# Per-slot arrival semaphores, one tensor for the last tiles, a wrapped tensor-engine main loop and a rewritten exact fp32 fallback

A Trainium2 kernel in raw Bass, reviewed for correctness before it was run.

## The reference

~~~python
import numpy as np
import jax
import jax.numpy as jnp
def _softmax(x, axis=-1):
    return jax.nn.softmax(x, axis=axis)
def _gelu(x):
    return jax.nn.gelu(x, approximate=True)
def _silu(x):
    return jax.nn.silu(x)
def _sigmoid(x):
    return jax.nn.sigmoid(x)
def _layernorm(x, axis=-1, eps=1e-05):
    m = jnp.mean(x, axis=axis, keepdims=True)
    v = jnp.var(x, axis=axis, keepdims=True)
    return (x - m) / jnp.sqrt(v + eps)
def _scatter_add(tgt, idx, src, axis=0):
    return tgt.at[idx].add(src)
def _segment_sum(src, seg, n):
    return jax.ops.segment_sum(src, seg, n)
kernel_name = 'mk_rec_standalone_d1_rec_r8_a2f685'
def setup_inputs(seed: int=0):
    np.random.seed(seed)
    _w = jnp.asarray
    def _rec_inputs():
        import jax
        import jax.numpy as jnp
        _rk = jax.random.key(seed)
        r_entity_idxs = jax.random.bernoulli(jax.random.fold_in(_rk, 1), 0.5, (1024, 12500)).astype(jnp.float32)
        return r_entity_idxs
    r_entity_idxs = _rec_inputs()
    def _L0_rec_setup():
        import jax, jax.numpy as jnp
        import numpy as np
        BATCH = 256
        N_ENTITIES = 12500
        LATENT = 128
        key = jax.random.key(seed)
        k1, k2 = jax.random.split(key)
        entity_idxs = jax.random.randint(k1, (BATCH, N_ENTITIES), 0, 2).astype(jnp.float32)
        W = jax.random.normal(k2, (LATENT, N_ENTITIES), dtype=jnp.float32) * (1.0 / np.sqrt(N_ENTITIES))
        return {'entity_idxs': entity_idxs, 'W': W}
    _L0_rec_all = _L0_rec_setup()
    _L0_rec_in = {k: v for k, v in _L0_rec_all.items() if k in ('W',)}
    del _L0_rec_all
    return {'r_entity_idxs': r_entity_idxs, 'L0_rec_W': _L0_rec_in['W']}
def reference(r_entity_idxs, L0_rec_W):
    import jax
    import jax.numpy as jnp
    def _L0_rec_ref(entity_idxs, W):
        import jax, jax.numpy as jnp
        import numpy as np
        BATCH = 256
        N_ENTITIES = 12500
        LATENT = 128
        entities = jnp.einsum('be,le->bl', entity_idxs, W)
        s = jnp.sum(entity_idxs, axis=1)
        s_safe = jnp.where(s != 0, s, 1.0)
        scale = jnp.where(s != 0, 1.0 / s_safe, 1.0)
        return entities * scale[:, None]
    y = _L0_rec_ref(r_entity_idxs, L0_rec_W)
    return y
_drawn_inputs = setup_inputs
def setup_inputs(seed=0):
    import zlib
    import numpy as np
    out = dict(_drawn_inputs(seed))
    spreads = {}
    factors = {}
    for name, (base, spread) in spreads.items():
        noise = np.random.default_rng([zlib.crc32(name.encode()), seed]).standard_normal(out[name].shape)
        drawn = base * np.exp(spread * noise) if base else spread * noise
        out[name] = jnp.asarray(drawn.astype(out[name].dtype))
    for name, factor in factors.items():
        out[name] = (out[name] * factor).astype(out[name].dtype)
    return out
~~~

## The kernel before

This version passed the check below.

~~~python
from contextlib import ExitStack
import concourse.bass as bass
from concourse import mybir
F32 = mybir.dt.float32
BF16 = mybir.dt.bfloat16
U16 = mybir.dt.uint16
I32 = mybir.dt.int32
ALU = mybir.AluOpType
ACT = mybir.ActivationFunctionType
AX = mybir.AxisListType
P = 128
LOW, TOP = 0, 1
PARTS = 3
UNIT = 3
SLOTS = 6
RING = SLOTS * UNIT
ROUNDS = 5
UNITS = ROUNDS * SLOTS
LOOP = UNITS * UNIT
PIECES = (3, 3, 4, 4, 4,
          4, 4, 4, 3, 3,
          4, 4, 4, 3, 3,
          3, 3, 3, 3, 2, 2, 2,
          2, 2, 2, 2, 2, 2, 2, 1, 1, 1, 1)
LAST = 6
FINAL = ((0, 2, 0, 6), (2, 4, 0, 6), (4, 6, 0, 6), (6, 7, 0, 6), (7, 8, 0, 4), (7, 8, 4, 6))
PAIRS = ((0, 2), (2, 4), (4, 6), (6, 7), (7, 8))
ALONE = LAST - UNIT
KEPT = 4
def edges(short, B, L):
    shapes = [(P, B + (1 + UNIT + ALONE) * L), (short, B + L)]
    shapes += [(P, (j1 - j0) * (b1 - b0) * P) for b0, b1, j0, j1 in FINAL]
    at, table = 0, []
    for rows, cols in shapes:
        table.append((at, rows, cols))
        at += rows * cols
    return table
def rec_kernel(nc, loop, ends, out, E):
    B, L = out.shape
    BANKS = B // P
    ROW = B + L
    short = E - (1 + LOOP + LAST) * P
    table = edges(short, B, L)
    ONES = PARTS * L
    N = ONES + 1
    NF = len(FINAL)
    CHECKS = 2 + UNITS + NF
    FIRST_TILE = [sum(PIECES[:k]) for k in range(len(PIECES))]
    assert 0 < short <= P and N < 512 and sum(PIECES) == LOOP and SLOTS % 2 == 0
    assert all(a % RING + n <= RING for a, n in zip(FIRST_TILE, PIECES))
    def edge(k):
        at, rows, cols = table[k]
        return ends[at:at + rows * cols].rearrange("(p f) -> p f", p=rows)
    def piece(k):
        at = FIRST_TILE[k] * P * ROW
        return loop[at:at + PIECES[k] * P * ROW].rearrange("(p j f) -> p j f", p=P, j=PIECES[k])
    with ExitStack() as ctx:
        def sb(name, shape, dt):
            return ctx.enter_context(nc.sbuf_tensor(name, shape, dt))
        def sem(name):
            return ctx.enter_context(nc.semaphore(name))
        xw = sb("xw", [P, RING, ROW], F32)
        xw_head = sb("xw_head", [P, B + (1 + UNIT + ALONE) * L], F32)
        xw_short = sb("xw_short", [P, ROW], F32)
        x_final = [sb(f"x_final{k}", [P, (j1 - j0) * (b1 - b0) * P], F32) for k, (b0, b1, j0, j1) in enumerate(FINAL)]
        w_rest = sb("w_rest", [P, 4, UNIT * L], F32)
        parts_head = sb("parts_head", [P, 1, N], BF16)
        parts_short = sb("parts_short", [P, 1, N], BF16)
        parts = sb("parts", [P, SLOTS, UNIT, N], BF16)
        parts_alone = sb("parts_alone", [P, ALONE, N], BF16)
        low_max = sb("low_max", [P, 2 * CHECKS], F32)
        act_out = sb("act_out", [P, 2, UNIT * B // 2], BF16)
        any_low = sb("any_low", [P, 1], BF16)
        one = sb("one", [P, 1], BF16)
        inexact = sb("inexact", [1, 1], I32)
        row_sum = sb("row_sum", [P, BANKS, 3], F32)
        y_sum = sb("y_sum", [P, BANKS, L], F32)
        y = sb("y", [P, BANKS, L], F32)
        kept = sb("kept", [P, KEPT, ROW + 1], F32)
        w_full_last = sb("w_full_last", [P, ALONE, L + 1], F32)
        acc = ctx.enter_context(nc.psum_tensor("acc", [P, BANKS, 512], F32))
        def half(words, dt, h):
            return words.bitcast(dt).rearrange("p j (f h) -> p j f h", h=2)[:, :, :, h]
        def top(words):
            return half(words, BF16, TOP)
        def low(words):
            return half(words, U16, LOW)
        def tiles(words, n):
            return words.rearrange("p (j f) -> p j f", j=n)
        def unit_x(s, c0=0, c1=B):
            return xw[:, s * UNIT:(s + 1) * UNIT, c0:c1]
        def unit_w(s):
            return xw[:, s * UNIT:(s + 1) * UNIT, B:ROW]
        head_in = sem("head_in")
        short_in = sem("short_in")
        piece_in = [sem(f"piece_in_{k}") for k in range(len(PIECES))]
        landed = sem("landed")
        final_in = [sem(f"final_in_{k}") for k in range(NF)]
        ones_set = sem("ones_set")
        rest_done = sem("rest_done")
        top_parts_done = sem("top_parts_done")
        lo_done = sem("lo_done")
        products_done = sem("products_done")
        dve_checked = sem("dve_checked")
        act_checked = sem("act_checked")
        bank_full = sem("bank_full")
        sum_step = sem("sum_step")
        inverse_done = sem("inverse_done")
        y_summed = sem("y_summed")
        y_ready = sem("y_ready")
        y_last_ready = sem("y_last_ready")
        y_out = sem("y_out")
        low_known = sem("low_known")
        low_summed = sem("low_summed")
        path_known = sem("path_known")
        full_in = sem("full_in")
        full_last_in = sem("full_last_in")
        full_used = sem("full_used")
        full_bank = sem("full_bank")
        full_step = sem("full_step")
        full_ready = sem("full_ready")
        full_out = sem("full_out")
        block = ctx.enter_context(nc.Block())
        HEAD_SPLIT, UNIT_0_SPLIT, SHORT_SPLIT, ALONE_SPLIT = 1, 2, 3, 4
        def unit_split(u):
            return u + 4
        HEAD_REST, UNIT_0_REST, SHORT_REST, ALONE_REST = 2, 0, 2, 3
        w_head = xw_head[:, B:ROW]
        w_unit_0 = xw_head[:, ROW:ROW + UNIT * L]
        w_alone = xw_head[:, ROW + UNIT * L:]
        def used(u):
            return u + 7
        out_pairs = out.rearrange("(p b) l -> p b l", b=BANKS)
        def dve_share(k):
            return x_final[k].shape[1] // 4
        @block.gpsimd
        def _(pool):
            nc.gpsimd.memset(parts_head[:, :, ONES:N], 1.0)
            nc.gpsimd.memset(parts_short[:, :, ONES:N], 1.0)
            nc.gpsimd.memset(parts[:, :, :, ONES:N], 1.0)
            nc.gpsimd.memset(parts_alone[:, :, ONES:N], 1.0)
            nc.gpsimd.memset(kept[:, :, ROW:ROW + 1], 1.0)
            nc.gpsimd.memset(w_full_last[:, :, L:L + 1], 1.0)
            nc.gpsimd.memset(one[:, :], 1.0)
            nc.gpsimd.memset(low_max[:, :], 0.0).then_inc(ones_set, 1)
            for k, n in enumerate(PIECES):
                pool.wait_ge(piece_in[k], 16)
                pool.sem_inc(landed, n)
        @block.sync
        def _(sp):
            sp.dma_start(xw_head[:, :], edge(0)).then_inc(head_in, 16)
            sp.dma_start(xw_short[0:short, :], edge(1)).then_inc(short_in, 16)
            for k, n in enumerate(PIECES):
                last_unit = (FIRST_TILE[k] + n - 1) // UNIT
                if last_unit >= SLOTS:
                    sp.wait_ge(products_done, used(last_unit - SLOTS))
                    sp.wait_ge(dve_checked, used(last_unit - SLOTS))
                    sp.wait_ge(act_checked, used(last_unit - SLOTS))
                j = FIRST_TILE[k] % RING
                sp.dma_start(xw[:, j:j + n, :], piece(k)).then_inc(piece_in[k], 16)
            for k in range(NF):
                sp.dma_start(x_final[k][:, :], edge(2 + k)).then_inc(final_in[k], 16)
            for b0, b1 in PAIRS:
                if b1 < BANKS:
                    sp.wait_ge(y_ready, b1)
                else:
                    sp.wait_ge(y_last_ready, 1)
                sp.dma_start(out_pairs[:, b0:b1, :], y[:, b0:b1, :]).then_inc(y_out, 16)
            def wait_out():
                sp.wait_ge(y_out, 16 * len(PAIRS))
            sp.wait_ge(path_known, 1)
            with sp.If(sp.value_load(inexact[0:1, 0:1], min_val=0, max_val=1) != 0):
                head_w = tiles(edge(0)[:, B:], 1 + UNIT + ALONE)
                sp.dma_start(w_full_last[:, :, 0:L], head_w[:, 1 + UNIT:, :]).then_inc(full_last_in, 16)
                sp.dma_start(kept[:, 1:1 + UNIT, B:ROW], head_w[:, 1:1 + UNIT, :]).then_inc(full_in, 16)
                sp.dma_start(kept[0:short, 0, 0:ROW], edge(1)).then_inc(full_in, 16)
                sp.wait_ge(full_used, 1)
                sp.dma_start(kept[:, 0, 0:ROW], edge(0)[:, 0:ROW]).then_inc(full_in, 16)
                for k, n in enumerate(PIECES):
                    for j in range(n):
                        t = FIRST_TILE[k] + j
                        sp.wait_ge(full_used, t + 2)
                        sp.dma_start(kept[:, t % KEPT, 0:ROW], piece(k)[:, j, :]).then_inc(full_in, 16)
                wait_out()
                sp.wait_ge(full_ready, BANKS)
                sp.dma_start(out_pairs, y[:, :, :]).then_inc(full_out, 16)
                sp.wait_ge(full_out, 16)
            wait_out()
        @block.scalar
        def _(act):
            def split(words, parts, n, buf, count, rows=P):
                nc.scalar.activation(parts[0:rows, :, 0:L], top(words), ACT.Copy)
                act.wait_ge(rest_done, count)
                rest = top(tiles(w_rest[0:rows, buf, 0:n * L], n))
                nc.scalar.activation(parts[0:rows, :, L:2 * L], rest, ACT.Copy).then_inc(top_parts_done, 1)
            def low_sum(words, col, buf, rows=P):
                n, f = words.shape[1:]
                return nc.scalar.activation(tiles(act_out[0:rows, buf, 0:n * f], n), low(words), ACT.Copy,
                                            accum_out=low_max[0:rows, bass.ds(CHECKS + col, 1)])
            act.wait_ge(head_in, 16)
            split(tiles(w_head, 1), parts_head, 1, HEAD_REST, HEAD_SPLIT)
            split(tiles(w_unit_0, UNIT), parts[:, 0, :, :], UNIT, UNIT_0_REST, UNIT_0_SPLIT)
            act.wait_ge(short_in, 16)
            split(tiles(xw_short[0:short, B:ROW], 1), parts_short, 1, SHORT_REST, SHORT_SPLIT, rows=short)
            split(tiles(w_alone, ALONE), parts_alone, ALONE, ALONE_REST, ALONE_SPLIT)
            act.wait_ge(ones_set, 1)
            low_sum(tiles(xw_head[:, B // 2:B], 1), 0, 1).then_inc(act_checked, 5)
            low_sum(tiles(xw_short[0:short, B // 2:B], 1), 1, 0, rows=short).then_inc(act_checked, 1)
            with act.Fori(0, ROUNDS) as i:
                for s in range(SLOTS):
                    u = SLOTS * i + s
                    act.wait_ge(landed, UNIT * u + UNIT)
                    act.wait_ge(products_done, used(u + 1 - SLOTS))
                    split(unit_w(s), parts[:, (s + 1) % SLOTS, :, :], UNIT, (s + 1) % 2, unit_split(u + 1))
                    act.wait_ge(act_checked, used(u - 2))
                    low_sum(unit_x(s, B // 2), u + 2, (s + 1) % 2).then_inc(act_checked, 1)
            def check(k):
                act.wait_ge(final_in[k], 16)
                act.wait_ge(act_checked, used(UNITS + k - 2))
                low_sum(tiles(x_final[k][:, dve_share(k):], 1), 2 + UNITS + k, (k + 1) % 2).then_inc(act_checked, 1)
            def scale(pair):
                act.wait_ge(inverse_done, pair + 1)
                act.wait_ge(y_summed, pair + 1)
                for b in range(*PAIRS[pair]):
                    nc.scalar.activation(y[:, b, :], y_sum[:, b, :], ACT.Copy,
                                         scale=row_sum[:, b, 2:3]).then_inc(y_ready, 1)
            check(0)
            check(1)
            scale(0)
            check(2)
            scale(1)
            check(3)
            check(4)
            scale(2)
            check(5)
            scale(3)
        @block.vector
        def _(dve):
            def rest(words, n, buf, rows=P):
                nc.vector.tensor_tensor(tiles(w_rest[0:rows, buf, 0:n * L], n), words, top(words),
                                        ALU.subtract).then_inc(rest_done, 1)
            def lo(parts, n, buf, count, rows=P):
                dve.wait_ge(rest_done, count)
                words = tiles(w_rest[0:rows, buf, 0:n * L], n)
                nc.vector.tensor_tensor(parts[0:rows, :, 2 * L:3 * L], words, top(words),
                                        ALU.subtract).then_inc(lo_done, 1)
            def low_largest(words, col, rows=P):
                return nc.vector.tensor_reduce(low_max[0:rows, bass.ds(col, 1)], low(words), AX.XY, ALU.max)
            dve.wait_ge(head_in, 16)
            rest(tiles(w_head, 1), 1, HEAD_REST)
            lo(parts_head, 1, HEAD_REST, HEAD_SPLIT)
            rest(tiles(w_unit_0, UNIT), UNIT, UNIT_0_REST)
            lo(parts[:, 0, :, :], UNIT, UNIT_0_REST, UNIT_0_SPLIT)
            dve.wait_ge(short_in, 16)
            dve.wait_ge(top_parts_done, HEAD_SPLIT)
            rest(tiles(xw_short[0:short, B:ROW], 1), 1, SHORT_REST, rows=short)
            lo(parts_short, 1, SHORT_REST, SHORT_SPLIT, rows=short)
            rest(tiles(w_alone, ALONE), ALONE, ALONE_REST)
            lo(parts_alone, ALONE, ALONE_REST, ALONE_SPLIT)
            dve.wait_ge(ones_set, 1)
            low_largest(tiles(xw_head[:, 0:B // 2], 1), 0).then_inc(dve_checked, 5)
            low_largest(tiles(xw_short[0:short, 0:B // 2], 1), 1, rows=short).then_inc(dve_checked, 1)
            with dve.Fori(0, ROUNDS) as i:
                for s in range(SLOTS):
                    u = SLOTS * i + s
                    dve.wait_ge(landed, UNIT * u + UNIT)
                    dve.wait_ge(top_parts_done, unit_split(u - 1))
                    rest(unit_w(s), UNIT, (s + 1) % 2)
                    dve.wait_ge(products_done, used(u + 1 - SLOTS))
                    lo(parts[:, (s + 1) % SLOTS, :, :], UNIT, (s + 1) % 2, unit_split(u + 1))
                    low_largest(unit_x(s, 0, B // 2), u + 2).then_inc(dve_checked, 1)
            def check(k):
                dve.wait_ge(final_in[k], 16)
                low_largest(tiles(x_final[k][:, 0:dve_share(k)], 1), 2 + UNITS + k).then_inc(dve_checked, 1)
            def row_sum_is_zero(b0, b1, col):
                return nc.vector.tensor_scalar(row_sum[:, b0:b1, 0], acc[:, b0:b1, col], 0.0, None, ALU.is_equal)
            def safe_row_sum(b0, b1, col):
                return nc.vector.tensor_tensor(row_sum[:, b0:b1, 1], acc[:, b0:b1, col], row_sum[:, b0:b1, 0], ALU.add)
            def inverse_row_sum(b0, b1):
                return nc.vector.reciprocal(row_sum[:, b0:b1, 2], row_sum[:, b0:b1, 1])
            def add_parts(b0, b1):
                return nc.vector.tensor_reduce(y_sum[:, b0:b1, :],
                                               acc[:, b0:b1, 0:ONES].rearrange("p b (k l) -> p b l k", k=PARTS),
                                               AX.X, ALU.add)
            def finish(pair):
                b0, b1 = PAIRS[pair]
                dve.wait_ge(bank_full, pair + 1)
                row_sum_is_zero(b0, b1, ONES).then_inc(sum_step, 1)
                add_parts(b0, b1).then_inc(y_summed, 1)
                dve.wait_ge(sum_step, 2 * pair + 1)
                safe_row_sum(b0, b1, ONES).then_inc(sum_step, 1)
                dve.wait_ge(sum_step, 2 * pair + 2)
                inverse_row_sum(b0, b1).then_inc(inverse_done, 1)
            check(0)
            check(1)
            finish(0)
            check(2)
            finish(1)
            check(3)
            check(4)
            finish(2)
            check(5)
            finish(3)
            finish(4)
            dve.wait_ge(inverse_done, len(PAIRS))
            dve.wait_ge(y_summed, len(PAIRS))
            nc.vector.tensor_scalar(y[:, BANKS - 1, :], y_sum[:, BANKS - 1, :], row_sum[:, BANKS - 1, 2:3], None,
                                    ALU.mult).then_inc(y_last_ready, 1)
            dve.wait_ge(act_checked, used(UNITS - 1 + NF))
            dve.wait_ge(dve_checked, used(UNITS - 1 + NF))
            nc.vector.tensor_reduce(any_low[:, :], low_max[:, :], AX.X, ALU.max).then_inc(low_known, 1)
            dve.wait_ge(low_summed, 1)
            nc.vector.tensor_scalar(inexact[0:1, 0:1], acc[0:1, 0, N:N + 1], 0.0, None,
                                    ALU.is_gt).then_inc(path_known, 1)
            dve.wait_ge(path_known, 1)
            with dve.If(dve.value_load(inexact[0:1, 0:1], min_val=0, max_val=1) != 0):
                dve.wait_ge(y_out, 16 * len(PAIRS))
                dve.wait_ge(full_bank, BANKS)
                row_sum_is_zero(0, BANKS, L).then_inc(full_step, 1)
                dve.wait_ge(full_step, 1)
                safe_row_sum(0, BANKS, L).then_inc(full_step, 1)
                dve.wait_ge(full_step, 2)
                inverse_row_sum(0, BANKS).then_inc(full_step, 1)
                dve.wait_ge(full_step, 3)
                for b in range(BANKS):
                    nc.vector.tensor_scalar(y[:, b, :], acc[:, b, 0:L], row_sum[:, b, 2:3], None,
                                            ALU.mult).then_inc(full_ready, 1)
        @block.tensor
        def _(pe):
            def product(b, x, parts, first=False, last=False):
                return nc.tensor.matmul(acc[:, b, 0:N], x, parts, start=first, stop=last)
            def multiply(x, parts, first=False):
                for b in range(BANKS):
                    mm = product(b, x[:, b * P:(b + 1) * P], parts, first)
                return mm
            def wait_split(count):
                pe.wait_ge(top_parts_done, count)
                pe.wait_ge(lo_done, count)
            pe.wait_ge(ones_set, 1)
            pe.wait_ge(head_in, 16)
            wait_split(HEAD_SPLIT)
            multiply(top(tiles(xw_head[:, 0:B], 1))[:, 0, :], parts_head[:, 0, :], first=True).then_inc(products_done, 5)
            pe.wait_ge(short_in, 16)
            wait_split(SHORT_SPLIT)
            multiply(top(tiles(xw_short[0:short, 0:B], 1))[:, 0, :],
                     parts_short[0:short, 0, :]).then_inc(products_done, 1)
            with pe.Fori(0, ROUNDS) as i:
                for s in range(SLOTS):
                    wait_split(unit_split(SLOTS * i + s))
                    for j in range(UNIT):
                        pe.wait_ge(landed, RING * i + UNIT * s + j + 1)
                        mm = multiply(top(unit_x(s))[:, j, :], parts[:, s, j, :])
                    mm.then_inc(products_done, 1)
            def last_tiles(k, weights, product, split_count=None):
                b0, b1, j0, j1 = FINAL[k]
                x = tiles(x_final[k][:, :], j1 - j0)
                for b in range(b0, b1):
                    for j in range(j0, j1):
                        if split_count and k == b == 0 and j == ALONE:
                            wait_split(split_count)
                        mm = product(b, x, j - j0, (b - b0) * P, weights(j), j == LAST - 1)
                    if j1 == LAST:
                        yield b, mm
            def last_parts(j):
                return parts_alone[:, j, :] if j < ALONE else parts[:, 0, j - ALONE, :]
            def last_product(b, x, j, c, parts, last):
                return product(b, top(x)[:, j, c:c + P], parts, last=last)
            for k in range(NF):
                pe.wait_ge(final_in[k], 16)
                for b, mm in last_tiles(k, last_parts, last_product, unit_split(UNITS)):
                    if b == FINAL[k][1] - 1:
                        mm.then_inc(bank_full, 1)
            pe.wait_ge(low_known, 1)
            nc.tensor.matmul(acc[0:1, 0, N:N + 1], any_low[:, :], one[:, :], start=True,
                             stop=True).then_inc(low_summed, 1)
            pe.wait_ge(path_known, 1)
            with pe.If(pe.value_load(inexact[0:1, 0:1], min_val=0, max_val=1) != 0):
                def product_full(b, x, w, first=False, last=False):
                    return nc.tensor.matmul(acc[:, b, 0:L + 1], x, w, start=first, stop=last)
                def multiply_kept(x, w):
                    for b in range(BANKS):
                        mm = product_full(b, kept[:, x % KEPT, b * P:(b + 1) * P], kept[:, w % KEPT, B:ROW + 1])
                    mm.then_inc(full_used, 1)
                pe.wait_ge(full_in, 32)
                for b in range(BANKS):
                    mm = product_full(b, kept[0:short, 0, b * P:(b + 1) * P], kept[0:short, 0, B:ROW + 1], first=True)
                mm.then_inc(full_used, 1)
                pe.wait_ge(full_in, 48)
                multiply_kept(0, 0)
                with pe.Fori(0, LOOP // KEPT) as i:
                    for j in range(KEPT):
                        pe.wait_ge(full_in, 16 * KEPT * i + 16 * (j + 4))
                        multiply_kept(j, j - UNIT)
                for t in range(LOOP // KEPT * KEPT, LOOP):
                    pe.wait_ge(full_in, 16 * (t + 4))
                    multiply_kept(t, t - UNIT)
                pe.wait_ge(full_last_in, 16)
                def last_full(j):
                    return w_full_last[:, j, :] if j < ALONE else kept[:, (LOOP + j - ALONE - UNIT) % KEPT, B:ROW + 1]
                def last_product_full(b, x, j, c, w, last):
                    return product_full(b, x[:, j, c:c + P], w, last=last)
                for k in range(NF):
                    for b, mm in last_tiles(k, last_full, last_product_full):
                        mm.then_inc(full_bank, 1)
def kernel(r_entity_idxs, L0_rec_W):
    import numpy as np
    import concourse.bacc as bacc
    from concourse.bass_utils import run_bass_kernel_spmd
    x, w = np.asarray(r_entity_idxs), np.asarray(L0_rec_W)
    (B, E), L = x.shape, w.shape[0]
    x_t = x.reshape(P, B // P, E).transpose(2, 1, 0).reshape(E, B)
    w_t = w.T
    short = E - (1 + LOOP + LAST) * P
    x_tiles = x_t[short:].reshape(-1, P, B)
    w_tiles = w_t[short:].reshape(-1, P, L)
    def side_by_side(*groups):
        return np.concatenate([tile for group in groups for tile in group], axis=1)
    head_x, x_tiles = x_tiles[0], x_tiles[1:]
    head_w, w_tiles, last_w = w_tiles[0], w_tiles[1:], w_tiles[-LAST:]
    w_later = np.concatenate([w_tiles[UNIT:LOOP], last_w[ALONE:]])
    loop, at = [], 0
    for n in PIECES:
        loop.append(np.concatenate([x_tiles[at:at + n], w_later[at:at + n]], axis=2).transpose(1, 0, 2))
        at += n
    ends = [side_by_side([head_x, head_w], w_tiles[:UNIT], last_w[:ALONE]), np.concatenate([x_t[:short], w_t[:short]], axis=1)]
    for b0, b1, j0, j1 in FINAL:
        ends.append(side_by_side(x_tiles[at + j0:at + j1, :, b0 * P:b1 * P]))
    nc = bacc.Bacc("TRN2", target_bir_lowering=False, num_devices=1)
    arrays = {"loop": np.concatenate([part.reshape(-1) for part in loop]),
              "ends": np.concatenate([part.reshape(-1) for part in ends])}
    loop_t = nc.dram_tensor("loop", arrays["loop"].shape, F32, kind="ExternalInput").ap()
    ends_t = nc.dram_tensor("ends", arrays["ends"].shape, F32, kind="ExternalInput").ap()
    out = nc.dram_tensor("out", (B, L), F32, kind="ExternalOutput").ap()
    rec_kernel(nc, loop_t, ends_t, out, E)
    result = run_bass_kernel_spmd(nc, [arrays], core_ids=[0])
    return result.results[0]["out"]
~~~

## The change

The change makes the kernel smaller and finer grained. Each ring slot gets its own arrival semaphore, counted per round. The last six tiles land bank by bank in a single `x_final` tensor. The tensor engine's main part sits in a two-trip loop whose first trip skips the body, so the code is passed over once before it is run. The exact fp32 fallback drops its `kept` ring, reuses the finished `xw` space for all weights plus one row tile, and becomes register-indexed loops in place of unrolled code.

~~~diff
--- before.py
+++ after.py
@@ -1,5 +1,6 @@
 from contextlib import ExitStack
+from itertools import groupby
 import concourse.bass as bass
 from concourse import mybir
 F32 = mybir.dt.float32
 BF16 = mybir.dt.bfloat16
@@ -20,17 +21,17 @@
 PIECES = (3, 3, 4, 4, 4,
           4, 4, 4, 3, 3,
           4, 4, 4, 3, 3,
           3, 3, 3, 3, 2, 2, 2,
-          2, 2, 2, 2, 2, 2, 2, 1, 1, 1, 1)
+          2, 2, 2, 2, 2, 1, 1, 1, 1, 1, 1, 1, 1)
 LAST = 6
-FINAL = ((0, 2, 0, 6), (2, 4, 0, 6), (4, 6, 0, 6), (6, 7, 0, 6), (7, 8, 0, 4), (7, 8, 4, 6))
+FINAL = tuple((b, 0, LAST) for b in range(7)) + ((7, 0, 4), (7, 4, LAST))
+CHECKED = ((0, 2), (2, 4), (4, 6), (6, 7), (7, 8), (8, 9))
 PAIRS = ((0, 2), (2, 4), (4, 6), (6, 7), (7, 8))
 ALONE = LAST - UNIT
-KEPT = 4
 def edges(short, B, L):
     shapes = [(P, B + (1 + UNIT + ALONE) * L), (short, B + L)]
-    shapes += [(P, (j1 - j0) * (b1 - b0) * P) for b0, b1, j0, j1 in FINAL]
+    shapes += [(P, (j1 - j0) * P) for _, j0, j1 in FINAL]
     at, table = 0, []
     for rows, cols in shapes:
         table.append((at, rows, cols))
         at += rows * cols
@@ -42,10 +43,10 @@
     short = E - (1 + LOOP + LAST) * P
     table = edges(short, B, L)
     ONES = PARTS * L
     N = ONES + 1
-    NF = len(FINAL)
-    CHECKS = 2 + UNITS + NF
+    NF, NC = len(FINAL), len(CHECKED)
+    CHECKS = 2 + UNITS + NC
     FIRST_TILE = [sum(PIECES[:k]) for k in range(len(PIECES))]
     assert 0 < short <= P and N < 512 and sum(PIECES) == LOOP and SLOTS % 2 == 0
     assert all(a % RING + n <= RING for a, n in zip(FIRST_TILE, PIECES))
     def edge(k):
@@ -61,9 +62,9 @@
             return ctx.enter_context(nc.semaphore(name))
         xw = sb("xw", [P, RING, ROW], F32)
         xw_head = sb("xw_head", [P, B + (1 + UNIT + ALONE) * L], F32)
         xw_short = sb("xw_short", [P, ROW], F32)
-        x_final = [sb(f"x_final{k}", [P, (j1 - j0) * (b1 - b0) * P], F32) for k, (b0, b1, j0, j1) in enumerate(FINAL)]
+        x_final = sb("x_final", [P, BANKS, LAST, P], F32)
         w_rest = sb("w_rest", [P, 4, UNIT * L], F32)
         parts_head = sb("parts_head", [P, 1, N], BF16)
         parts_short = sb("parts_short", [P, 1, N], BF16)
         parts = sb("parts", [P, SLOTS, UNIT, N], BF16)
@@ -75,10 +76,8 @@
         inexact = sb("inexact", [1, 1], I32)
         row_sum = sb("row_sum", [P, BANKS, 3], F32)
         y_sum = sb("y_sum", [P, BANKS, L], F32)
         y = sb("y", [P, BANKS, L], F32)
-        kept = sb("kept", [P, KEPT, ROW + 1], F32)
-        w_full_last = sb("w_full_last", [P, ALONE, L + 1], F32)
         acc = ctx.enter_context(nc.psum_tensor("acc", [P, BANKS, 512], F32))
         def half(words, dt, h):
             return words.bitcast(dt).rearrange("p j (f h) -> p j f h", h=2)[:, :, :, h]
         def top(words):
@@ -90,12 +89,16 @@
         def unit_x(s, c0=0, c1=B):
             return xw[:, s * UNIT:(s + 1) * UNIT, c0:c1]
         def unit_w(s):
             return xw[:, s * UNIT:(s + 1) * UNIT, B:ROW]
+        WHOLE = 1 + LOOP + LAST
+        room = xw.rearrange("p r f -> p (r f)")
+        w_full = tiles(room[:, 0:(WHOLE + 1) * (L + 1)], WHOLE + 1)
+        x_full = room[:, (WHOLE + 1) * (L + 1):(WHOLE + 1) * (L + 1) + B]
         head_in = sem("head_in")
         short_in = sem("short_in")
         piece_in = [sem(f"piece_in_{k}") for k in range(len(PIECES))]
-        landed = sem("landed")
+        slot_in = [sem(f"slot_in_{j}") for j in range(RING)]
         final_in = [sem(f"final_in_{k}") for k in range(NF)]
         ones_set = sem("ones_set")
         rest_done = sem("rest_done")
         top_parts_done = sem("top_parts_done")
@@ -112,10 +115,11 @@
         y_out = sem("y_out")
         low_known = sem("low_known")
         low_summed = sem("low_summed")
         path_known = sem("path_known")
-        full_in = sem("full_in")
-        full_last_in = sem("full_last_in")
+        full_ones_set = sem("full_ones_set")
+        full_w_in = sem("full_w_in")
+        full_x_in = sem("full_x_in")
         full_used = sem("full_used")
         full_bank = sem("full_bank")
         full_step = sem("full_step")
         full_ready = sem("full_ready")
@@ -130,23 +134,26 @@
         w_alone = xw_head[:, ROW + UNIT * L:]
         def used(u):
             return u + 7
         out_pairs = out.rearrange("(p b) l -> p b l", b=BANKS)
-        def dve_share(k):
-            return x_final[k].shape[1] // 4
+        def last_words(c):
+            (b, j, _), (b1, _, j1) = FINAL[CHECKED[c][0]], FINAL[CHECKED[c][1] - 1]
+            words = x_final.rearrange("p b j f -> p (b j f)")
+            return words[:, (b * LAST + j) * P:(b1 * LAST + j1) * P]
+        def dve_share(c):
+            return last_words(c).shape[1] // 4
         @block.gpsimd
         def _(pool):
             nc.gpsimd.memset(parts_head[:, :, ONES:N], 1.0)
             nc.gpsimd.memset(parts_short[:, :, ONES:N], 1.0)
             nc.gpsimd.memset(parts[:, :, :, ONES:N], 1.0)
             nc.gpsimd.memset(parts_alone[:, :, ONES:N], 1.0)
-            nc.gpsimd.memset(kept[:, :, ROW:ROW + 1], 1.0)
-            nc.gpsimd.memset(w_full_last[:, :, L:L + 1], 1.0)
             nc.gpsimd.memset(one[:, :], 1.0)
             nc.gpsimd.memset(low_max[:, :], 0.0).then_inc(ones_set, 1)
             for k, n in enumerate(PIECES):
                 pool.wait_ge(piece_in[k], 16)
-                pool.sem_inc(landed, n)
+                for j in range(n):
+                    pool.sem_inc(slot_in[FIRST_TILE[k] % RING + j], 1)
         @block.sync
         def _(sp):
             sp.dma_start(xw_head[:, :], edge(0)).then_inc(head_in, 16)
             sp.dma_start(xw_short[0:short, :], edge(1)).then_inc(short_in, 16)
@@ -157,10 +164,10 @@
                     sp.wait_ge(dve_checked, used(last_unit - SLOTS))
                     sp.wait_ge(act_checked, used(last_unit - SLOTS))
                 j = FIRST_TILE[k] % RING
                 sp.dma_start(xw[:, j:j + n, :], piece(k)).then_inc(piece_in[k], 16)
-            for k in range(NF):
-                sp.dma_start(x_final[k][:, :], edge(2 + k)).then_inc(final_in[k], 16)
+            for k, (b, j0, j1) in enumerate(FINAL):
+                sp.dma_start(x_final[:, b, j0:j1, :], tiles(edge(2 + k), j1 - j0)).then_inc(final_in[k], 16)
             for b0, b1 in PAIRS:
                 if b1 < BANKS:
                     sp.wait_ge(y_ready, b1)
                 else:
@@ -170,18 +177,31 @@
                 sp.wait_ge(y_out, 16 * len(PAIRS))
             sp.wait_ge(path_known, 1)
             with sp.If(sp.value_load(inexact[0:1, 0:1], min_val=0, max_val=1) != 0):
                 head_w = tiles(edge(0)[:, B:], 1 + UNIT + ALONE)
-                sp.dma_start(w_full_last[:, :, 0:L], head_w[:, 1 + UNIT:, :]).then_inc(full_last_in, 16)
-                sp.dma_start(kept[:, 1:1 + UNIT, B:ROW], head_w[:, 1:1 + UNIT, :]).then_inc(full_in, 16)
-                sp.dma_start(kept[0:short, 0, 0:ROW], edge(1)).then_inc(full_in, 16)
-                sp.wait_ge(full_used, 1)
-                sp.dma_start(kept[:, 0, 0:ROW], edge(0)[:, 0:ROW]).then_inc(full_in, 16)
+                def load_w(first, n, source, rows=P):
+                    sp.dma_start(w_full[0:rows, first:first + n, 0:L], source).then_inc(full_w_in, 16)
+                load_w(WHOLE, 1, tiles(edge(1)[:, B:], 1), rows=short)
+                load_w(0, 1 + UNIT, head_w[:, 0:1 + UNIT, :])
+                load_w(1 + LOOP, ALONE, head_w[:, 1 + UNIT:, :])
                 for k, n in enumerate(PIECES):
-                    for j in range(n):
-                        t = FIRST_TILE[k] + j
-                        sp.wait_ge(full_used, t + 2)
-                        sp.dma_start(kept[:, t % KEPT, 0:ROW], piece(k)[:, j, :]).then_inc(full_in, 16)
+                    ahead = UNIT if FIRST_TILE[k] < LOOP - UNIT else LAST
+                    load_w(1 + FIRST_TILE[k] + ahead, n, piece(k)[:, :, B:ROW])
+                def load_x(t, source):
+                    sp.wait_ge(full_used, t + 1)
+                    sp.dma_start(tiles(x_full, BANKS), source).then_inc(full_x_in, 16)
+                load_x(0, tiles(edge(0)[:, 0:B], BANKS))
+                t = 1
+                for n, same in groupby(PIECES):
+                    count = len(list(same))
+                    rows = loop[(t - 1) * P * ROW:(t - 1 + count * n) * P * ROW].rearrange(
+                        "(k p j b f) -> k j p b f", k=count, p=P, j=n, f=P)
+                    with sp.Fori(0, count) as k:
+                        with sp.Fori(0, n) as j:
+                            load_x(n * k + j + t, rows[k, j, :, 0:BANKS, :])
+                    t += count * n
+                with sp.Fori(0, LAST) as j:
+                    load_x(j + t, x_final[:, :, j, :])
                 wait_out()
                 sp.wait_ge(full_ready, BANKS)
                 sp.dma_start(out_pairs, y[:, :, :]).then_inc(full_out, 16)
                 sp.wait_ge(full_out, 16)
@@ -208,17 +228,19 @@
             low_sum(tiles(xw_short[0:short, B // 2:B], 1), 1, 0, rows=short).then_inc(act_checked, 1)
             with act.Fori(0, ROUNDS) as i:
                 for s in range(SLOTS):
                     u = SLOTS * i + s
-                    act.wait_ge(landed, UNIT * u + UNIT)
+                    act.wait_ge(slot_in[UNIT * s + UNIT - 1], i + 1)
                     act.wait_ge(products_done, used(u + 1 - SLOTS))
                     split(unit_w(s), parts[:, (s + 1) % SLOTS, :, :], UNIT, (s + 1) % 2, unit_split(u + 1))
                     act.wait_ge(act_checked, used(u - 2))
                     low_sum(unit_x(s, B // 2), u + 2, (s + 1) % 2).then_inc(act_checked, 1)
-            def check(k):
-                act.wait_ge(final_in[k], 16)
-                act.wait_ge(act_checked, used(UNITS + k - 2))
-                low_sum(tiles(x_final[k][:, dve_share(k):], 1), 2 + UNITS + k, (k + 1) % 2).then_inc(act_checked, 1)
+            def check(c):
+                for k in range(*CHECKED[c]):
+                    act.wait_ge(final_in[k], 16)
+                act.wait_ge(act_checked, used(UNITS + c - 2))
+                low_sum(tiles(last_words(c)[:, dve_share(c):], 1), 2 + UNITS + c,
+                        (c + 1) % 2).then_inc(act_checked, 1)
             def scale(pair):
                 act.wait_ge(inverse_done, pair + 1)
                 act.wait_ge(y_summed, pair + 1)
                 for b in range(*PAIRS[pair]):
@@ -262,17 +284,18 @@
             low_largest(tiles(xw_short[0:short, 0:B // 2], 1), 1, rows=short).then_inc(dve_checked, 1)
             with dve.Fori(0, ROUNDS) as i:
                 for s in range(SLOTS):
                     u = SLOTS * i + s
-                    dve.wait_ge(landed, UNIT * u + UNIT)
+                    dve.wait_ge(slot_in[UNIT * s + UNIT - 1], i + 1)
                     dve.wait_ge(top_parts_done, unit_split(u - 1))
                     rest(unit_w(s), UNIT, (s + 1) % 2)
                     dve.wait_ge(products_done, used(u + 1 - SLOTS))
                     lo(parts[:, (s + 1) % SLOTS, :, :], UNIT, (s + 1) % 2, unit_split(u + 1))
                     low_largest(unit_x(s, 0, B // 2), u + 2).then_inc(dve_checked, 1)
-            def check(k):
-                dve.wait_ge(final_in[k], 16)
-                low_largest(tiles(x_final[k][:, 0:dve_share(k)], 1), 2 + UNITS + k).then_inc(dve_checked, 1)
+            def check(c):
+                for k in range(*CHECKED[c]):
+                    dve.wait_ge(final_in[k], 16)
+                low_largest(tiles(last_words(c)[:, 0:dve_share(c)], 1), 2 + UNITS + c).then_inc(dve_checked, 1)
             def row_sum_is_zero(b0, b1, col):
                 return nc.vector.tensor_scalar(row_sum[:, b0:b1, 0], acc[:, b0:b1, col], 0.0, None, ALU.is_equal)
             def safe_row_sum(b0, b1, col):
                 return nc.vector.tensor_tensor(row_sum[:, b0:b1, 1], acc[:, b0:b1, col], row_sum[:, b0:b1, 0], ALU.add)
@@ -305,18 +328,19 @@
             dve.wait_ge(inverse_done, len(PAIRS))
             dve.wait_ge(y_summed, len(PAIRS))
             nc.vector.tensor_scalar(y[:, BANKS - 1, :], y_sum[:, BANKS - 1, :], row_sum[:, BANKS - 1, 2:3], None,
                                     ALU.mult).then_inc(y_last_ready, 1)
-            dve.wait_ge(act_checked, used(UNITS - 1 + NF))
-            dve.wait_ge(dve_checked, used(UNITS - 1 + NF))
+            dve.wait_ge(act_checked, used(UNITS - 1 + NC))
+            dve.wait_ge(dve_checked, used(UNITS - 1 + NC))
             nc.vector.tensor_reduce(any_low[:, :], low_max[:, :], AX.X, ALU.max).then_inc(low_known, 1)
             dve.wait_ge(low_summed, 1)
             nc.vector.tensor_scalar(inexact[0:1, 0:1], acc[0:1, 0, N:N + 1], 0.0, None,
                                     ALU.is_gt).then_inc(path_known, 1)
             dve.wait_ge(path_known, 1)
             with dve.If(dve.value_load(inexact[0:1, 0:1], min_val=0, max_val=1) != 0):
+                nc.vector.memset(w_full[:, :, L:L + 1], 1.0).then_inc(full_ones_set, 1)
                 dve.wait_ge(y_out, 16 * len(PAIRS))
-                dve.wait_ge(full_bank, BANKS)
+                dve.wait_ge(full_bank, 1)
                 row_sum_is_zero(0, BANKS, L).then_inc(full_step, 1)
                 dve.wait_ge(full_step, 1)
                 safe_row_sum(0, BANKS, L).then_inc(full_step, 1)
                 dve.wait_ge(full_step, 2)
@@ -335,74 +359,57 @@
                 return mm
             def wait_split(count):
                 pe.wait_ge(top_parts_done, count)
                 pe.wait_ge(lo_done, count)
-            pe.wait_ge(ones_set, 1)
-            pe.wait_ge(head_in, 16)
-            wait_split(HEAD_SPLIT)
-            multiply(top(tiles(xw_head[:, 0:B], 1))[:, 0, :], parts_head[:, 0, :], first=True).then_inc(products_done, 5)
-            pe.wait_ge(short_in, 16)
-            wait_split(SHORT_SPLIT)
-            multiply(top(tiles(xw_short[0:short, 0:B], 1))[:, 0, :],
-                     parts_short[0:short, 0, :]).then_inc(products_done, 1)
-            with pe.Fori(0, ROUNDS) as i:
-                for s in range(SLOTS):
-                    wait_split(unit_split(SLOTS * i + s))
-                    for j in range(UNIT):
-                        pe.wait_ge(landed, RING * i + UNIT * s + j + 1)
-                        mm = multiply(top(unit_x(s))[:, j, :], parts[:, s, j, :])
-                    mm.then_inc(products_done, 1)
-            def last_tiles(k, weights, product, split_count=None):
-                b0, b1, j0, j1 = FINAL[k]
-                x = tiles(x_final[k][:, :], j1 - j0)
-                for b in range(b0, b1):
-                    for j in range(j0, j1):
-                        if split_count and k == b == 0 and j == ALONE:
-                            wait_split(split_count)
-                        mm = product(b, x, j - j0, (b - b0) * P, weights(j), j == LAST - 1)
-                    if j1 == LAST:
-                        yield b, mm
+            with pe.Fori(0, 2) as turn:
+                with pe.If(turn != 0):
+                    pe.wait_ge(ones_set, 1)
+                    pe.wait_ge(head_in, 16)
+                    wait_split(HEAD_SPLIT)
+                    multiply(top(tiles(xw_head[:, 0:B], 1))[:, 0, :], parts_head[:, 0, :], first=True).then_inc(products_done, 5)
+                    pe.wait_ge(short_in, 16)
+                    wait_split(SHORT_SPLIT)
+                    multiply(top(tiles(xw_short[0:short, 0:B], 1))[:, 0, :],
+                             parts_short[0:short, 0, :]).then_inc(products_done, 1)
+                    with pe.Fori(0, ROUNDS) as i:
+                        for s in range(SLOTS):
+                            wait_split(unit_split(SLOTS * i + s))
+                            for j in range(UNIT):
+                                pe.wait_ge(slot_in[UNIT * s + j], i + 1)
+                                mm = multiply(top(unit_x(s))[:, j, :], parts[:, s, j, :])
+                            mm.then_inc(products_done, 1)
             def last_parts(j):
                 return parts_alone[:, j, :] if j < ALONE else parts[:, 0, j - ALONE, :]
-            def last_product(b, x, j, c, parts, last):
-                return product(b, top(x)[:, j, c:c + P], parts, last=last)
-            for k in range(NF):
+            for k, (b, j0, j1) in enumerate(FINAL):
                 pe.wait_ge(final_in[k], 16)
-                for b, mm in last_tiles(k, last_parts, last_product, unit_split(UNITS)):
-                    if b == FINAL[k][1] - 1:
-                        mm.then_inc(bank_full, 1)
+                for j in range(j0, j1):
+                    if k == 0 and j == ALONE:
+                        wait_split(unit_split(UNITS))
+                    x = half(x_final[:, b, j:j + 1, :], BF16, TOP)[:, 0, :]
+                    mm = product(b, x, last_parts(j), last=j == LAST - 1)
+                if j1 == LAST and any(b + 1 == end for _, end in PAIRS):
+                    mm.then_inc(bank_full, 1)
             pe.wait_ge(low_known, 1)
             nc.tensor.matmul(acc[0:1, 0, N:N + 1], any_low[:, :], one[:, :], start=True,
                              stop=True).then_inc(low_summed, 1)
             pe.wait_ge(path_known, 1)
             with pe.If(pe.value_load(inexact[0:1, 0:1], min_val=0, max_val=1) != 0):
                 def product_full(b, x, w, first=False, last=False):
                     return nc.tensor.matmul(acc[:, b, 0:L + 1], x, w, start=first, stop=last)
-                def multiply_kept(x, w):
+                def multiply_full(w, last=False):
                     for b in range(BANKS):
-                        mm = product_full(b, kept[:, x % KEPT, b * P:(b + 1) * P], kept[:, w % KEPT, B:ROW + 1])
-                    mm.then_inc(full_used, 1)
-                pe.wait_ge(full_in, 32)
+                        mm = product_full(b, x_full[:, b * P:(b + 1) * P], w, last=last)
+                    return mm
+                pe.wait_ge(full_ones_set, 1)
+                pe.wait_ge(full_w_in, 16 * (3 + len(PIECES)))
                 for b in range(BANKS):
-                    mm = product_full(b, kept[0:short, 0, b * P:(b + 1) * P], kept[0:short, 0, B:ROW + 1], first=True)
+                    mm = product_full(b, xw_short[0:short, b * P:(b + 1) * P], w_full[0:short, WHOLE, :], first=True)
                 mm.then_inc(full_used, 1)
-                pe.wait_ge(full_in, 48)
-                multiply_kept(0, 0)
-                with pe.Fori(0, LOOP // KEPT) as i:
-                    for j in range(KEPT):
-                        pe.wait_ge(full_in, 16 * KEPT * i + 16 * (j + 4))
-                        multiply_kept(j, j - UNIT)
-                for t in range(LOOP // KEPT * KEPT, LOOP):
-                    pe.wait_ge(full_in, 16 * (t + 4))
-                    multiply_kept(t, t - UNIT)
-                pe.wait_ge(full_last_in, 16)
-                def last_full(j):
-                    return w_full_last[:, j, :] if j < ALONE else kept[:, (LOOP + j - ALONE - UNIT) % KEPT, B:ROW + 1]
-                def last_product_full(b, x, j, c, w, last):
-                    return product_full(b, x[:, j, c:c + P], w, last=last)
-                for k in range(NF):
-                    for b, mm in last_tiles(k, last_full, last_product_full):
-                        mm.then_inc(full_bank, 1)
+                with pe.Fori(0, WHOLE - 1) as t:
+                    pe.wait_ge(full_x_in, 16 * t + 16)
+                    multiply_full(w_full[:, t, :]).then_inc(full_used, 1)
+                pe.wait_ge(full_x_in, 16 * WHOLE)
+                multiply_full(w_full[:, WHOLE - 1, :], last=True).then_inc(full_bank, 1)
 def kernel(r_entity_idxs, L0_rec_W):
     import numpy as np
     import concourse.bacc as bacc
     from concourse.bass_utils import run_bass_kernel_spmd
@@ -422,10 +429,10 @@
     for n in PIECES:
         loop.append(np.concatenate([x_tiles[at:at + n], w_later[at:at + n]], axis=2).transpose(1, 0, 2))
         at += n
     ends = [side_by_side([head_x, head_w], w_tiles[:UNIT], last_w[:ALONE]), np.concatenate([x_t[:short], w_t[:short]], axis=1)]
-    for b0, b1, j0, j1 in FINAL:
-        ends.append(side_by_side(x_tiles[at + j0:at + j1, :, b0 * P:b1 * P]))
+    for b, j0, j1 in FINAL:
+        ends.append(side_by_side(x_tiles[at + j0:at + j1, :, b * P:(b + 1) * P]))
     nc = bacc.Bacc("TRN2", target_bir_lowering=False, num_devices=1)
     arrays = {"loop": np.concatenate([part.reshape(-1) for part in loop]),
               "ends": np.concatenate([part.reshape(-1) for part in ends])}
     loop_t = nc.dram_tensor("loop", arrays["loop"].shape, F32, kind="ExternalInput").ap()
~~~

## The check

The check is the build for the chip, then a run in the instruction-level simulator with its race detector on. The run must end, and the outputs must be finite and agree with the reference within bounds. The ways it can end:

A. it passes
B. a data race: two accesses to the same memory (SBUF, PSUM or DRAM) that nothing orders, a PSUM bank conflict among them
C. a semaphore race: a wait that different increments can meet, or an increment or clear that is not ordered with a wait and can change what the wait sees
D. deadlock or hang: instructions wait on each other for ever, whether the build finds the cycle, the simulator stops, or the run times out
E. NaN or inf turns up in an output or on the way
F. wrong values: finite, but they differ from the reference by more than the check allows
G. a read of memory that was never written or still holds another tile's data, or an access out of bounds
H. the build refuses the kernel: no space, an operand or instruction that the hardware rules do not allow, or a check of the builder such as low-precision accumulation
I. the chip stops the program with an error

## The review, before the run

Sizes: B=1024, L=128, BANKS=8, ROW=1152, LOOP=90, LAST=6, short=84, N=385. The new `PIECES` has 35 entries. Its last round is 5·2+8·1=18, so the sum is 90 and no piece crosses the ring end.

**Arrival semaphores.** Only Pool increments `slot_in`, once per slot per round, after `pool.wait_ge(piece_in[k], 16)`. The DMA page of the Trainium skill says that only the full 16 means the data has landed. ACT and DVE wait only on `slot_in[UNIT * s + UNIT - 1]` for `i + 1`. Pool works through pieces in order, so that increment follows the waits for the unit's earlier slots. PE waits on each slot. A slot's next increment needs a DMA that SP holds behind `products_done`, `dve_checked` and `act_checked` at `used(last_unit - SLOTS)`. A slot therefore cannot run a round ahead of a reader. Five increments meet waits of 1 to 5.

**Two-trip loop.** On `turn` 0 the `pe.If(turn != 0)` body is skipped, with no wait and no increment. On `turn` 1 everything runs once. `products_done` gets 5+1+30=36=`used(29)`, as before. `first=True` executes once per bank. A loop inside a conditional was already built in the old fallback; a conditional on a loop value is new.

**Last tiles.** `edges` and the host both use (P, (j1-j0)·P) per `FINAL` entry, j-major, matching `x_final[:, b, j0:j1, :]`. PE waits `final_in[k]` for each entry. `bank_full` is raised for b=1, 3, 5, 6 and 7, and b=7 only on the entry with `j1 == LAST`. That is five increments for five `finish` calls. PE completes in order, so bank 0 is done when bank 1 signals. DVE reads banks PE has left, so there is no new bank overlap.

**Checks.** `last_words` gives 1536, 1536, 1536, 768, 512 and 256 words, covering 48·128 exactly. Each `check(c)` waits for every `final_in` in its range. ACT's largest share is 1152, inside the 1536 columns of `act_out`. CHECKS=38 and `low_max` has 76 columns, with the highest index 75. `act_checked` and `dve_checked` reach 6+30+6=42=`used(UNITS - 1 + NC)`.

**Low-half test.** Its `start=True` matmul in bank 0 clears written-bits, not data (PSUM page of the Trainium skill). It waits for `low_known`, after bank 0 was read.

**Fallback.** The inputs are exact 0 or 1, so the low halves are zero, `inexact` is 0, and this code is built but not run.
- Space: 98·129+1024=13666 words of 20736 in `xw`, which is finished by then.
- Weights: tiles 0–3 and 91–93 come from the head. Pieces go to 1+first+3, and the single-tile pieces 87–89 go to 94–96. The short tile is index 97. No piece straddles 87.
- Counts: 38 weight loads against `16 * (3 + len(PIECES))`. `load_x(t)` waits `full_used >= t + 1`, and PE supplies 1+96=97 for t=96. The last wait is 16·97.
- Ones: the memset writes column L, the DMAs write 0:L, and PE waits on both.
- Row view: ROW=9·128, so `0:BANKS` selects the x part. The group offsets follow `t`.

**Space and names.** SBUF falls because `kept` and `w_full_last` go; the total is roughly 160 KB per partition. There are about 93 semaphores; of the 256 on the core some are reserved. `groupby` is imported, and `tiles` is defined before `room` uses it.

**Numerics.** The main path has the same products, the same per-bank tile order and the same row-sum handling. Nothing is read unwritten: `low_max` is zeroed before `ones_set`.

The place deserving least trust is the register-addressed code: `rows[k, j, :, 0:BANKS, :]`, `x_final[:, :, j, :]` as a DMA source, `w_full[:, t, :]` as an fp32 matmul operand, and `pe.If(turn != 0)`. Only the build can object to the first three. The earlier version already used register-valued offsets through `bass.ds` and register-valued waits, so support is likely.

Chances: A 82%, B 4%, C 3%, D 3%, E 1%, F 2%, G 1%, H 4%, I 0%.

Forecast: A

## The result

The version passed the check. It also gave the right result on a Trainium2 chip.

## Why

The version passed the check, and the chip gave the right result. For the code that ran, the orderings below explain why. No run with a part left out is shown, so the share of each place is read from the code.

**Slot semaphores.** Pool is the only engine that raises `slot_in`. It does so after `pool.wait_ge(piece_in[k], 16)`, with `pool.sem_inc(slot_in[FIRST_TILE[k] % RING + j], 1)`. The 90 loop tiles over 18 slots give each slot five increments, which meet waits of `i + 1` from 1 to 5.

ACT and DVE name only the unit's last slot, in `slot_in[UNIT * s + UNIT - 1]`. This is enough because Pool takes the pieces in order, so it has already waited for the unit's two earlier slots. Had the DMAs raised `slot_in` directly, the last slot's count would not in general show that the others had landed. The DMA page of the Trainium skill says that completion is not first-in-first-out, even for one issuing engine.

**Reuse of the ring.** Before a piece overwrites a slot, SP waits on `products_done`, `dve_checked` and `act_checked` at `used(last_unit - SLOTS)`. Tile 82, the first of the single-tile pieces, lies in unit 27, so the wait is `used(21)` = 28. PE reaches that with 5 + 1 + 22 increments, the last for unit 21. The finer pieces change `last_unit`, and the formula follows.

**The two-trip loop.** `with pe.If(turn != 0):` lets the body run on the second trip only. `products_done` then ends at 5 + 1 + 30 = 36 = `used(29)`. Were the body to run on both trips, every wait on the later pass would already be met. Its `first=True` product would start the sums over, and the ring would hold only what was loaded last. The right result rules this out.

**The last tiles.** Checks 0, 1 and 2 now span two DMAs each. Check 0 reads 1536 words, which are banks 0 and 1 from two transfers. `for k in range(*CHECKED[c]):` waits for both. A wait for only the later one would leave the other without a wait.

**Bank hand-over.** `if j1 == LAST and any(b + 1 == end for _, end in PAIRS):` raises `bank_full` for banks 1, 3, 5, 6 and 7, which gives five increments for five `finish` calls. Bank 7 comes in two entries, (7, 0, 4) and (7, 4, 6). Without the `j1 == LAST` term the first of them would also count. The wait for 5 in `finish(4)` could then pass before PE has added the last two tiles into bank 7.

**Layout.** Host and kernel both walk `FINAL` as `b, j0, j1`. The six ranges of `last_words` add up to 6144 words, which is all of `x_final`. ACT's largest share is 1152 columns, within the 1536 of `act_out`.

**The fp32 fallback.** The input is drawn as 0 or 1, whose fp32 words have zero low halves, so `inexact` is 0 and the three `If` bodies guarded by it are built but not run. By reading, their sizes and counts agree. The 98 weight tiles of 129 words and one row of 1024 make 13666 words, and `xw` has 20736. The 38 weight loads match `16 * (3 + len(PIECES))`. `load_x(t)` waits for `full_used` at `t + 1`, so one row load is in flight at a time.

The evidence does not settle whether the register-indexed addresses in the fallback, such as `rows[k, j, :, 0:BANKS, :]`, reach the right bytes. It also does not show what the race detector would say of that code.

## On a chip

A simulator pass leaves open effects of real timing. Here a Trainium2 run also gave the right result, but by the inputs in the code the fallback stays untaken there too, so its behaviour on a chip is not run.

## The review in hindsight

The review forecast A, and that was right. The deciding steps were the count of `slot_in` ("Five increments meet waits of 1 to 5"), with Pool's order covering the unit's earlier slots, and the count of `bank_full`, where bank 7 is signalled "only on the entry with `j1 == LAST`". Both were worked out with numbers from the code. It also saw that the fallback "is built but not run", which limits what the pass can say about that code.

There are two small flaws. The count "about 93 semaphores" is a little high: the listed names come to 89. And support for the register-addressed operands was argued only as "likely" from the earlier use of `bass.ds` and register-valued waits. The successful build settles that they are accepted, but not that they address the right bytes in the fallback.

## What to carry to other kernels

When one running counter is split into a semaphore per slot, name the single engine that raises them and check that its order covers the slots a reader does not wait for. Then count increments against waits for every round, and recheck the wait that lets a slot be overwritten. Where one reader now spans several DMAs, check that each has a wait, the reader's own or one made before the signal it waits for, because a later DMA's completion does not in general show that an earlier one has landed. A rewritten branch that the test inputs never enter is checked only by the build, so its counts and addresses have to be worked out by hand, and an input that enters it has to be run before its result can be relied on.
